# A change to a kernel

A Trainium2 kernel in raw Bass for eight cores. Each change is traced through the code before it is run; then its result is given, and at the end why.

## The inputs

The reference program's inputs, by name, type and shape, before any split over the cores:

~~~text
x: float32 [16, 512, 384]
adj: float32 [16, 512, 512]
L0_gnn_Wq: float32 [384, 384]
L0_gnn_bq: float32 [384]
L0_gnn_Wk: float32 [384, 384]
L0_gnn_bk: float32 [384]
L0_gnn_Wv: float32 [384, 384]
L0_gnn_bv: float32 [384]
L0_gnn_beta: float32 []
L1_gnn_Wl: float32 [2, 384, 384]
L1_gnn_bl: float32 [2, 384]
L1_gnn_Ws: float32 [2, 384, 384]
L1_gnn_bs: float32 [2, 384]
L1_gnn_Wr: float32 [2, 384, 384]
L1_gnn_br: float32 [2, 384]
L1_gnn_ln_w: float32 [2, 384]
L1_gnn_ln_b: float32 [2, 384]
~~~

## The kernel

This version passes the check below. Parts that the changes do not touch are left out, as marked.

~~~python
from contextlib import ExitStack
from math import sqrt
import concourse.bass as bass
from concourse import mybir
F32 = mybir.dt.float32
F16 = mybir.dt.float16
ALU = mybir.AluOpType
ACT = mybir.ActivationFunctionType
P = 128
GRAPHS, CORES = 16, 8
B, N, D = GRAPHS // CORES, 512, 384
H = 12
HD = D // H
T = N // P
C = D // P
G = P // HD
UNITS = H * T
STEPS = UNITS // G
LAYERS = 2
MATS = 3
PT_RING = 6
SP_RING = 5
W_SCALE = 16.0
SCORE_SCALE = 1.0 / (sqrt(HD) * W_SCALE * W_SCALE)
MASKED = -9000000000000000.0 / SCORE_SCALE
TEMPER = 1.0 / sqrt(D)
LN_EPS, CTX_EPS, SUM_EPS = 1e-5, 1e-12, 1e-10
BIG = 3.0e38
COPIES = 3
PACK = 16 * COPIES
WQ, WK, WV = 0, 1, 2
BV, GAIN, BETA = 0, 7, 9
MIX_WEIGHTS = range(3, 3 + MATS * LAYERS)
SPLITS = ((0, 0), (0, 1), (1, 0))
LN1, LN2, CTX = 0, 1, 2
NORMS = CTX + LAYERS
def w_mix(layer, mat):
    return 3 + MATS * layer + mat
def b_mix(layer, mat):
    return 1 + MATS * layer + mat
PER = {"h1": T, "qk": 2 * C, "v": T, "pv": STEPS, "ot": STEPS, "xt": LAYERS * T, "u": LAYERS * T,
       "pr": LAYERS * MATS * T, "wt": LAYERS * T, "cx": LAYERS * T}
SCORE_BANKS, TURN_BANKS, SIDE_BANKS = (0, 1), (2, 3), (6, 7)
LATE_BANKS = (4, 5)
WIDE_BANKS = SCORE_BANKS + LATE_BANKS
AHEAD = 2
EXP_AHEAD = 0
WARM_FIRST, WARM_BETWEEN = 12, 1
SLOTS = {}
def put(kind, b, *slots, first=0):
    for k, slot in enumerate(slots):
        SLOTS[kind, b, first + k] = slot
# ... lines 53 to 99 left out
LAGS = {
# ... lines 101 to 104 left out
}
def in_slots(engine):
    lags = LAGS.get(engine, {})
    out = {}
    for (kind, b, k), slot in sorted(SLOTS.items(), key=lambda w: (w[1] + lags.get(w[0][0], 0), w[0])):
        if engine != "pe" or kind in PER:
            slot += lags.get(kind, 0)
            n = int(slot // 1)
            out.setdefault((n, slot - n >= 0.5), []).append((kind, b, k))
    return out
# ... lines 115 to 129 left out
        table[w] = (bank, last[bank])
        last[bank], r = w, r + 1
    return table
def arrange():
    global ORDER, BANKS, SLOT_RANGE
    ORDER = {engine: in_slots(engine) for engine in ("pe", "act", "dve", "pool", "sp")}
    every = [n for order in ORDER.values() for n, _ in order]
    SLOT_RANGE = range(min(every), max(max(every), B * UNITS + 1) + 1)
    BANKS = place_banks()
arrange()
VECTOR_TAKES = [{3, 9, 10, 13, 15, 20, 22, 23, 26, 39, 41}, {6, 10, 21, 26, 34}]
ACT_DIVIDES = {(1, 0), (1, 1), (1, 2), (1, 3), (1, 5), (1, 6)}
POOL_BLOCKS = {(0, 0), (0, 2), (0, 3), (0, 6), (1, 2), (1, 3), (1, 4), (1, 6)}
POOL_MASKS = {(0, 0), (0, 1), (0, 2), (0, 3), (1, 0), (1, 1), (1, 3)}
POOL_SUMS = {(0, 0), (0, 2), (1, 0)}
VECTOR_HIGH = {(0, 2), (0, 4)}
def pieces_to(per, b, k):
    return [(bb, kk) for bb in range(b + 1) for kk in range(per if bb < b else k + 1)]
def wait_both(eng, sems, chosen, per, b, k):
    for which in range(2):
        n = sum((w in chosen) == which for w in pieces_to(per, b, k))
        if n:
            eng.wait_ge(sems[which], n)
def taken_by_vector(i, n):
    return n in VECTOR_TAKES[i]
def takes(i, n, vector):
    return sum(taken_by_vector(a, m) == vector for a in range(i + 1) for m in range(UNITS if a < i else n + 1))
def build(nc, x, adj, weights, rows, cols, beta, heads, out):
    ctx = ExitStack()
    with ctx:
        def sb(name, shape, dt=F32):
            return ctx.enter_context(nc.sbuf_tensor(name, shape, dt))
        def sem(name):
            return ctx.enter_context(nc.semaphore(name))
        w16 = sb("w16", [P, 3 + MATS * LAYERS, C, 2, D], F16)
        q_pack = sb("q_pack", [COPIES * HD, H, N], F16)
        k_pack = sb("k_pack", [COPIES * HD, H, N], F16)
        qk_split = sb("qk_split", [P, 2, 2, N], F16)
        v_nat = sb("v_nat", [P, T, D])
        h1_t = sb("h1_t", [P, 2, C, N], F16)
        ht = sb("ht", [P, 2, C, N], F16)
        x_res = sb("x_res", [P, B, T, D])
        xn = sb("xn", [P, T, D])
        maskb = sb("maskb", [P, T, N])
        adj_mix = sb("adj_mix", [P, T, N])
        sp = sb("sp", [P, SP_RING, N])
        pt = sb("pt", [P, PT_RING, N])
        u_sb = sb("u_sb", [P, T, N])
        wt = sb("wt", [P, 2, T, N], F16)
# ... lines 179 to 200 left out
        u_dia = sb("u_dia", [P, T])
        ln_st = sb("ln_st", [P, NORMS, T, 6])
        ln_mv = sb("ln_mv", [P, NORMS, T, 2])
        ln_ve = sb("ln_ve", [P, NORMS, T])
        ln_rs = sb("ln_rs", [P, NORMS, T])
        minus_half = sb("minus_half", [P, 1])
        mask_t = hs[:, :, :].rearrange("p t d -> p (t d)")[:, 0:N]
        ps = ctx.enter_context(nc.psum_tensor("ps", [P, 8, N], F32))
        filled = {k: sem(f"filled_{k}") for k in PER}
        emptied = {k: sem(f"emptied_{k}") for k in PER}
        made = sem("made")
        consts = sem("consts")
        tri_made = sem("tri_made")
        const_dma = sem("const_dma")
        bv_loaded = sem("bv_loaded")
        rows_loaded = sem("rows_loaded")
        x_loaded = [sem(f"x_loaded{t}") for t in range(T)]
        x1_loaded = sem("x1_loaded")
        w_loaded = [sem(f"w_loaded{j}") for j in range(4)]
        wv_loaded = sem("wv_loaded")
        w_hi = [sem(f"w_hi{j}") for j in range(3)]
        w_lo = [sem(f"w_lo{j}") for j in range(3)]
        w_scaled = sem("w_scaled")
        rest_loaded = [sem(f"rest_loaded{j}") for j in range(2)]
        rest_hi = [sem(f"rest_hi{j}") for j in range(2)]
# ... lines 226 to 230 left out
        scored = sem("scored")
# ... lines 232 to 255 left out
        u_norm = [sem("u_norm_dve"), sem("u_norm_act")]
        u_raw = sem("u_raw")
        pr_hi = sem("pr_hi")
        pr_lo = sem("pr_lo")
        wt_hi = sem("wt_hi")
        wd_ready = [sem("wd_ready_dve"), sem("wd_ready_pool")]
        ln_stat = [sem(f"ln_stat{k}") for k in range(NORMS)]
        ln_aggr = [sem(f"ln_aggr{k}") for k in range(NORMS)]
        ln_eps = [sem(f"ln_eps{k}") for k in range(NORMS)]
        ln_inv = [sem(f"ln_inv{k}") for k in range(NORMS)]
        ln_half = [sem(f"ln_half{k}") for k in range(NORMS)]
        ln_out = [sem(f"ln_out{k}") for k in range(NORMS)]
        relued = sem("relued")
        fin = [sem("fin_dve"), sem("fin_pool")]
        NCONST = 2
        def nodes(t):
            return slice(P * t, P * t + P)
        def by_tile(dram, b):
            return dram[b].rearrange("(t p) d -> p t d", p=P)
        def bank_of(kind, b, k):
            return ps[:, BANKS[kind, b, k][0], :]
        def by_chunk(bank):
            return bank[:, 0:D].rearrange("p (c q) -> p c q", c=C)
        def split_of(b, k):
            w, m = k % 2, k // 2
            if m == 0 or (b, m) == (1, 2):
                return qk_split[:, w, :, :]
            return wt[:, w, 0:2, :] if m == 1 else wt[:, w, 2:4, :]
        def stage_of(j):
            return j if j < 2 else 2 + j % 2
        def turn_of(j):
            return 1 if j < 2 else (j - 1) // 2
        def staged(j):
            if j < 2:
                flat = pt[:, :, :].rearrange("p r n -> p (r n)")[:, j * C * D:(j + 1) * C * D]
            else:
                flat = (u_sb, adj_mix)[j % 2][:, :, :].rearrange("p t n -> p (t n)")[:, 0:C * D]
            return flat.rearrange("p (c d) -> p c d", c=C)
        def weight_source(j):
            return weights[j].rearrange("(c p) n -> p c n", p=P)
        FIRST, REST = slice(0, P), slice(P, D)
        def wait_packed(eng, b, w, m):
            eng.wait_ge(packed[b][w][m], PACK)
        def wait_spilled(eng, b, w, m):
            eng.wait_ge(spilled[b][w][m], 16)
        def wait_taken(eng, i, n):
            for vector in range(2):
                if takes(i, n, vector):
                    eng.wait_ge(pt_ready[vector], takes(i, n, vector))
        def wait_staging_read(eng):
            for j in (WQ, WK):
                eng.wait_ge(w_lo[j], 1)
                eng.wait_ge(rest_lo[j], 1)
        def mask_block(engine, t, above):
            return engine.tensor_tensor(wd[:, above, :, t, :], wt[:, :, t, nodes(t)], tri[:, above, :, :], ALU.mult)
        block = ctx.enter_context(nc.Block())
        @block.tensor
        def _(pe):
            def take_bank(kind, b, k):
                bank, before = BANKS[kind, b, k]
                if before == "wide":
                    pe.wait_ge(masked, UNITS)
                elif before == "scores":
                    pe.wait_ge(masked, B * UNITS)
                elif before == "turned":
                    wait_taken(pe, B - 1, UNITS - 1)
                elif before:
                    pe.wait_ge(emptied[before[0]], PER[before[0]] * before[1] + before[2] + 1)
                return ps[:, bank, :]
            def split_product(dst, left, right, chunks):
                last = None
                terms = [(c, a, b) for c in chunks for a, b in SPLITS]
                for n, (c, a, b) in enumerate(terms):
                    last = nc.tensor.matmul(dst, left(c, a), right(c, b), start=(n == 0),
                                            stop=(n == len(terms) - 1))
                return last
            def turn(dst, src, tiles):
                for j in tiles:
                    last = nc.tensor.transpose(dst[:, nodes(j)], src(j), ident[:, :])
                return last
            def piece(kind, b, k):
                dst = take_bank(kind, b, k)
                if kind in ("h1", "xt"):
                    norm = LN1 if kind == "h1" else LN2 if k < T else CTX
                    if (kind, b) == ("h1", 0) and k:
                        warm(WARM_BETWEEN)
                    pe.wait_ge(ln_out[norm], T * b + k % T + 1)
                    last = turn(dst, lambda c: xn[:, k % T, nodes(c)], range(C))
                elif kind == "qk":
                    if b == 0 and k < 2:
                        pe.wait_ge(w_lo[WQ + k], 1)
                    elif b == 0 and k < 4:
                        pe.wait_ge(rest_lo[k % 2], 1)
                    for span in [nodes(t) for t in range(T)] if (b, k) == (0, 0) else [slice(0, N)]:
                        pe.wait_ge(emptied["h1"], T * b + span.stop // P)
                        last = split_product(dst[:, span], lambda c, a: w16[:, WQ + k % 2, c, a, nodes(k // 2)],
                                             lambda c, a: h1_t[:, a, c, span], range(C))
                elif kind == "v":
                    pe.wait_ge(emptied["h1"], T * b + k + 1)
                    if b == 0 and k == 0:
                        pe.wait_ge(w_lo[WV], 1)
# ... lines 357 to 392 left out
                else:
# ... lines 394 to 400 left out
                    for side, c in terms:
                        for a, bb in SPLITS:
# ... lines 403 to 405 left out
                            n += 1
                last.then_inc(filled[kind], 1)
            def group_scores(n):
                m, t = n // (G * T), n // G % T
# ... lines 410 to 412 left out
                    pe.wait_ge(masked, n)
                for a, bb in SPLITS:
                    for g in range(G):
                        rows_g = slice(HD * g, HD * g + HD)
                        last = nc.tensor.matmul(ps[:, WIDE_BANKS[g], :], split_of(0, 2 * m)[rows_g, a, nodes(t)],
                                                split_of(0, 2 * m + 1)[rows_g, bb, :], start=(a == bb), stop=(a == 1),
                                                tile_position=(HD * g, 0))
                        if a == 1:
                            last.then_inc(scored, 1)
            def scores(n):
                m, t, g = n // (G * T), n // G % T, n % G
                if n % (G * T) == 0:
                    for w in range(2):
                        wait_packed(pe, 1, w, m)
                pe.wait_ge(masked, UNITS + n - len(SCORE_BANKS) + 1)
                h = G * m + g
                nc.tensor.matmul(ps[:, SCORE_BANKS[n % len(SCORE_BANKS)], :], q_pack[:, h, nodes(t)], k_pack[:, h, :],
                                 start=True, stop=True).then_inc(scored, 1)
            def turn_probs(i, n):
                pe.wait_ge(exped, UNITS * i + n + 1)
                if n >= 2:
                    wait_taken(pe, i, n - 2)
                elif i:
                    wait_taken(pe, i - 1, UNITS + n - 2)
                turn(ps[:, TURN_BANKS[n % 2], :], lambda j: sp[:, (UNITS * i + n) % SP_RING, nodes(j)],
                     range(T)).then_inc(p_turned, 1)
            def warm(count):
                for _ in range(count):
                    last = nc.tensor.matmul(ps[:, SCORE_BANKS[0], :], tri[:, 0, 0, :],
                                            tri[:, :, :, :].rearrange("p s a q -> p (s a q)"), start=True, stop=True)
                last.then_inc(warmed, 1)
# ... lines 444 to 458 left out
        def _(act):
            def exps(i, n):
                r = (UNITS * i + n) % SP_RING
                act.wait_ge(masked, UNITS * i + n + 1)
                nc.scalar.activation(sp[:, r, :], sp[:, r, :], ACT.Exp, bias=neg_max[:, n:n + 1], scale=-1.0,
                                     accum_out=z_att[:, n:n + 1]).then_inc(exped, 1)
            def take_probs(i, n):
                if taken_by_vector(i, n):
                    return
                act.wait_ge(p_turned, UNITS * i + n + 1)
                if UNITS * i + n < PT_RING:
                    wait_staging_read(act)
                if UNITS * i + n >= PT_RING:
                    act.wait_ge(filled["pv"], STEPS * i + (n - PT_RING) // G + 1)
                nc.scalar.activation(pt[:, n % PT_RING, :], ps[:, TURN_BANKS[n % 2], :], ACT.Copy).then_inc(
                    pt_ready[0], 1)
            def step(kind, b, k):
# ... lines 476 to 486 left out
                elif kind == "ex":
                    t = k % T
                    act.wait_ge(filled["u"], PER["u"] * b + k - t + T)
                    act.wait_ge(u_shift, PER["u"] * b + k + 1)
                    nc.scalar.activation(u_sb[:, t, :], u_sb[:, t, :], ACT.Exp, bias=u_neg[:, t:t + 1],
                                         scale=TEMPER, accum_out=u_sum[:, t:t + 1]).then_inc(u_exp, 1)
                elif kind == "en" and (b, k) in ACT_DIVIDES:
                    t, due = k % T, PER["u"] * b + k + 1
                    act.wait_ge(u_inverted, due)
                    act.wait_ge(u_raw, due)
                    nc.scalar.activation(u_sb[:, t, :], u_sb[:, t, :], ACT.Copy,
                                         scale=u_inv[:, t:t + 1]).then_inc(u_norm[1], 1)
                elif kind == "fo" and (b, k) in POOL_SUMS:
                    act.wait_ge(ln_out[CTX + LAYERS - 1], T * b + k + 1)
                    nc.scalar.activation(xn[:, k, :], xn[:, k, :], ACT.Relu).then_inc(relued, 1)
                elif kind in ("h1", "xt"):
                    act.wait_ge(filled[kind], PER[kind] * b + k + 1)
                    into = h1_t if kind == "h1" else ht
                    nc.scalar.activation(into[:, 0, :, nodes(k % T)], by_chunk(bank_of(kind, b, k)), ACT.Relu).then_inc(
                        h1_hi if kind == "h1" else xt_hi, 1)
                elif kind == "qk":
                    w, m = k % 2, k // 2
                    act.wait_ge(consts, NCONST)
                    act.wait_ge(filled["qk"], PER["qk"] * b + k + 1)
                    if b and m < 2:
                        act.wait_ge(scored, G * T * (m + 1))
                    elif b:
                        wait_spilled(act, b, w, 0)
                    nc.scalar.activation(split_of(b, k)[:, 0, :], bank_of(kind, b, k), ACT.Identity,
                                         bias=col16[:, w, m:m + 1]).then_inc(qk_hi, 1)
                elif kind == "pv":
                    act.wait_ge(filled["pv"], STEPS * b + k + 1)
                    if STEPS * b + k >= 2:
                        act.wait_ge(filled["ot"], STEPS * b + k - 1)
                    nc.scalar.activation(o_t[:, k % 2, :], bank_of(kind, b, k)[:, 0:P], ACT.Copy).then_inc(
                        emptied["pv"], 1)
# ... lines 523 to 526 left out
                elif kind == "wt":
                    if (b, k) == (0, 0):
                        act.wait_ge(scored, UNITS)
                        for w in range(2):
                            wait_spilled(act, B - 1, w, 1)
                    act.wait_ge(filled["wt"], PER["wt"] * b + k + 1)
                    nc.scalar.activation(wt[:, 0, :, nodes(k % T)],
                                         bank_of(kind, b, k).rearrange("p (c q) -> p c q", c=T),
                                         ACT.Copy).then_inc(wt_hi, 1)
            def weight_hi(j):
                act.wait_ge(w_loaded[stage_of(j)], 16 * turn_of(j))
                of = slice(0, D) if j in MIX_WEIGHTS else FIRST
                nc.scalar.activation(w16[:, j, :, 0, of], staged(j)[:, :, of], ACT.Copy, scale=W_SCALE).then_inc(
                    mix_hi[0] if j in MIX_WEIGHTS else w_hi[j], 1)
            for t in range(1, T, 2):
                nc.scalar.dma_start(x_res[:, 0, t, :], by_tile(x, 0)[:, t, :]).then_inc(x_loaded[t], 16)
            nc.scalar.dma_start(col_t[:, :, :], cols).then_inc(const_dma, 16)
            nc.scalar.dma_start(beta_t[:, 0:1], beta).then_inc(const_dma, 16)
            for n in SLOT_RANGE:
                if 0 <= n + EXP_AHEAD < B * UNITS:
                    exps(*divmod(n + EXP_AHEAD, UNITS))
                for s in ORDER["act"].get((n, False), ()):
                    step(*s)
                if 0 <= n - 2 < B * UNITS:
                    take_probs(*divmod(n - 2, UNITS))
                for s in ORDER["act"].get((n, True), ()):
                    step(*s)
        @block.vector
        def _(dve):
            def mask_scores(i, n):
                t, r = n // G % T, (UNITS * i + n) % SP_RING
                if n < G * T and n % G == 0:
                    wait_both(dve, mask_ready, POOL_MASKS, T, i, t)
                if UNITS * i + n >= SP_RING:
                    dve.wait_ge(p_turned, UNITS * i + n - SP_RING + 1)
                dve.wait_ge(scored, UNITS * i + n + 1)
                bank = SCORE_BANKS[n % len(SCORE_BANKS)] if i else WIDE_BANKS[n % G]
                nc.vector.tensor_tensor_reduce(sp[:, r, :], ps[:, bank, :], maskb[:, t, :],
                                               -SCORE_SCALE, BIG, ALU.add, ALU.min,
                                               neg_max[:, n:n + 1]).then_inc(masked, 1)
            def take_probs(i, n):
                if not taken_by_vector(i, n):
                    return
                dve.wait_ge(p_turned, UNITS * i + n + 1)
                if UNITS * i + n < PT_RING:
                    wait_staging_read(dve)
                if UNITS * i + n >= PT_RING:
                    dve.wait_ge(filled["pv"], STEPS * i + (n - PT_RING) // G + 1)
                nc.vector.tensor_copy(pt[:, n % PT_RING, :], ps[:, TURN_BANKS[n % 2], :]).then_inc(pt_ready[1], 1)
            def make_mask(b, t):
                dve.wait_ge(consts, NCONST)
                dve.wait_ge(tri_made, 2)
                dve.wait_ge(mask_loaded[t], 16 * (b + 1))
                if T * b + t:
                    wait_both(dve, mask_ready, POOL_MASKS, T, *divmod(T * b + t - 1, T))
                nc.vector.tensor_scalar(mask_t, maskb[:, t, :], 0.0, MASKED, ALU.is_le,
                                        ALU.mult).then_inc(mask_half, 1)
                dve.wait_ge(mask_half, sum(w not in POOL_MASKS for w in pieces_to(T, b, t)))
                nc.vector.scalar_tensor_tensor(out=maskb[:, t, :], in0=maskb[:, t, :], scalar=beta_t[:, 1:2],
                                               in1=mask_t, op0=ALU.mult, op1=ALU.add).then_inc(mask_ready[0], 1)
            def moments(norm, b, t):
                due = T * b + t + 1
                if norm == LN1:
                    if b == 0:
                        dve.wait_ge(x_loaded[t], 16)
                    else:
                        dve.wait_ge(x1_loaded, 16)
                    src = x_res[:, b, t, :]
                elif norm == LN2:
                    dve.wait_ge(x_added, STEPS * b + STEPS - T + t + 1)
                    src = x_res[:, b, t, :]
                else:
                    dve.wait_ge(emptied["cx"], PER["cx"] * b + T * (norm - CTX) + t + 1)
                    src = xn[:, t, :]
                nc.vector.bn_stats(ln_st[:, norm, t, :], src).then_inc(ln_stat[norm], 1)
                dve.wait_ge(ln_stat[norm], due)
                nc.vector.bn_aggr(ln_mv[:, norm, t, :], ln_st[:, norm, t, :]).then_inc(ln_aggr[norm], 1)
            def normalise(norm, b, t):
                due = T * b + t + 1
                dve.wait_ge(ln_inv[norm], due)
                mean, inv = ln_mv[:, norm, t, 0:1], ln_rs[:, norm, t:t + 1]
                if norm in (LN1, LN2):
                    if norm == LN1 and b or norm == LN2 and b == 0:
                        dve.wait_ge(filled["h1"], T * (b if norm == LN2 else b - 1) + t + 1)
                        if norm == LN2:
                            dve.wait_ge(filled["h1"], B * T)
                    elif norm == LN2:
                        wait_both(dve, fin, POOL_SUMS, T, b - 1, t)
                    nc.vector.tensor_scalar(xn[:, t, :], x_res[:, b, t, :], mean, inv, ALU.subtract,
                                            ALU.mult).then_inc(ln_out[norm], 1)
                else:
                    nc.vector.scalar_tensor_tensor(out=xn[:, t, :], in0=xn[:, t, :], scalar=mean,
                                                   in1=row_t[:, GAIN + norm - CTX, :], op0=ALU.subtract,
                                                   op1=ALU.mult).then_inc(ln_half[norm], 1)
                    dve.wait_ge(ln_half[norm], due)
                    nc.vector.scalar_tensor_tensor(out=xn[:, t, :], in0=xn[:, t, :], scalar=inv,
                                                   in1=row_t[:, BETA + norm - CTX, :], op0=ALU.mult,
                                                   op1=ALU.add).then_inc(ln_out[norm], 1)
            def step(kind, b, k):
                src = bank_of(kind, b, k) if kind in PER else None
                if kind == "wr":
                    dve.wait_ge(rest_hi[k], 1)
                    nc.vector.scalar_tensor_tensor(out=w16[:, k, :, 1, REST], in0=staged(k)[:, :, REST], scalar=W_SCALE,
                                                   in1=w16[:, k, :, 0, REST], op0=ALU.mult,
                                                   op1=ALU.subtract).then_inc(rest_lo[k], 1)
                elif kind == "mk" and (b, k) not in POOL_MASKS:
                    make_mask(b, k)
                elif kind == "wm" and k not in MIX_WEIGHTS:
                    weight_lo(k)
                elif kind == "wm" and (0, k - MIX_WEIGHTS[0]) in VECTOR_HIGH:
                    dve.wait_ge(w_loaded[stage_of(k)], 16 * turn_of(k))
                    nc.vector.tensor_scalar(w16[:, k, :, 0, :], staged(k), W_SCALE, None,
                                            ALU.mult).then_inc(mix_hi[1], 1)
                elif kind == "la":
                    moments(k // T, b, k % T)
                elif kind == "lb":
                    normalise(k // T, b, k % T)
                elif kind in ("h1", "xt"):
                    t = k % T
                    dve.wait_ge(h1_hi if kind == "h1" else xt_hi, PER[kind] * b + k + 1)
                    into = h1_t if kind == "h1" else ht
                    nc.vector.scalar_tensor_tensor(out=into[:, 1, :, nodes(t)], in0=by_chunk(src), scalar=0.0,
                                                   in1=into[:, 0, :, nodes(t)], op0=ALU.max,
                                                   op1=ALU.subtract).then_inc(emptied[kind], 1)
                elif kind == "qk":
                    w, m = k % 2, k // 2
                    dve.wait_ge(qk_hi, PER["qk"] * b + k + 1)
                    nc.vector.scalar_tensor_tensor(out=split_of(b, k)[:, 1, :], in0=src, scalar=col16[:, w, m:m + 1],
                                                   in1=split_of(b, k)[:, 0, :], op0=ALU.add,
                                                   op1=ALU.subtract).then_inc(emptied["qk"], 1)
                elif kind == "v":
                    if (b, k) == (0, 0):
                        dve.wait_ge(bv_loaded, 16)
                    elif k == 0:
                        dve.wait_ge(filled["pv"], STEPS * b)
                    dve.wait_ge(filled["v"], T * b + k + 1)
                    nc.vector.scalar_tensor_tensor(out=v_nat[:, k, :], in0=src[:, 0:D], scalar=1.0 / W_SCALE,
                                                   in1=row_t[:, BV, :], op0=ALU.mult,
                                                   op1=ALU.add).then_inc(emptied["v"], 1)
                elif kind == "ot":
# ... lines 667 to 670 left out
                    if STEPS * b + k >= 2:
                        dve.wait_ge(x_added, STEPS * b + k - 1)
                    dve.wait_ge(filled["ot"], STEPS * b + k + 1)
                    nc.vector.tensor_tensor(o_n[:, k % 2, :].rearrange("p (g e) -> p g e", g=G),
                                            src[:, 0:P].rearrange("p (g e) -> p g e", g=G),
                                            rz_att[:, of].unsqueeze(2).to_broadcast([P, G, HD]),
                                            ALU.mult).then_inc(emptied["ot"], 1)
                elif kind == "u":
                    t = k % T
# ... lines 680 to 743 left out
            def weight_lo(j):
                dve.wait_ge(w_hi[j], 1)
                nc.vector.scalar_tensor_tensor(out=w16[:, j, :, 1, FIRST], in0=staged(j)[:, :, FIRST], scalar=W_SCALE,
                                               in1=w16[:, j, :, 0, FIRST], op0=ALU.mult,
                                               op1=ALU.subtract).then_inc(w_lo[j], 1)
            for n in SLOT_RANGE:
                if 0 <= n + AHEAD < B * UNITS:
# ... lines 751 to 758 left out
        def _(pool):
            def inverse_root(norm, b, t):
                due = T * b + t + 1
                pool.wait_ge(ln_aggr[norm], due)
                var, ve = ln_mv[:, norm, t, 1:2], ln_ve[:, norm, t:t + 1]
                nc.gpsimd.tensor_scalar(ve, var, LN_EPS if norm in (LN1, LN2) else CTX_EPS, 1.0, ALU.add,
                                        ALU.mult).then_inc(ln_eps[norm], 1)
                pool.wait_ge(ln_eps[norm], due)
                nc.gpsimd.tensor_tensor(ln_rs[:, norm, t:t + 1], ve, minus_half[:, :], ALU.pow).then_inc(
                    ln_inv[norm], 1)
            def split_weight(j):
                pool.wait_ge(wv_loaded, 16)
                nc.gpsimd.tensor_scalar(staged(j), staged(j), W_SCALE, 1.0, ALU.mult, ALU.mult).then_inc(w_scaled, 1)
                pool.wait_ge(w_scaled, 1)
                nc.gpsimd.tensor_copy(w16[:, j, :, 0, :], staged(j)).then_inc(w_hi[j], 1)
                pool.wait_ge(w_hi[j], 1)
                nc.gpsimd.tensor_tensor(w16[:, j, :, 1, :], staged(j), w16[:, j, :, 0, :],
                                        ALU.subtract).then_inc(w_lo[j], 1)
            def mix_weight_lo(j):
                due = j - MIX_WEIGHTS[0] + 1
                wait_both(pool, mix_hi, VECTOR_HIGH, len(MIX_WEIGHTS), 0, due - 1)
                nc.gpsimd.tensor_scalar(staged(j), staged(j), W_SCALE, 1.0, ALU.mult, ALU.mult).then_inc(mix_scaled, 1)
                pool.wait_ge(mix_scaled, due)
                nc.gpsimd.tensor_tensor(w16[:, j, :, 1, :], staged(j), w16[:, j, :, 0, :],
                                        ALU.subtract).then_inc(mix_lo, 1)
            def make_mask(b, t):
                due = sum(w in POOL_MASKS for w in pieces_to(T, b, t))
                pool.wait_ge(consts, NCONST)
                pool.wait_ge(mask_loaded[t], 16 * (b + 1))
                wait_both(pool, mask_ready, POOL_MASKS, T, *divmod(T * b + t - 1, T))
                nc.gpsimd.tensor_scalar(mask_t, maskb[:, t, :], 0.0, MASKED, ALU.is_le,
                                        ALU.mult).then_inc(mask_where, 1)
                pool.wait_ge(mask_where, due)
                nc.gpsimd.tensor_scalar(maskb[:, t, :], maskb[:, t, :], beta_t[:, 1:2], 1.0, ALU.mult,
                                        ALU.mult).then_inc(mask_scaled, 1)
                pool.wait_ge(mask_scaled, due)
                nc.gpsimd.tensor_tensor(maskb[:, t, :], maskb[:, t, :], mask_t, ALU.add).then_inc(mask_ready[1], 1)
            def step(kind, b, k):
                if kind == "wm" and k in MIX_WEIGHTS:
                    mix_weight_lo(k)
                elif kind == "mk" and (b, k) in POOL_MASKS:
                    make_mask(b, k)
                elif kind == "wv":
                    split_weight(WV)
                elif kind == "la":
                    inverse_root(k // T, b, k % T)
                elif kind == "pr" and k % MATS < 2:
                    layer, t, mat = k // (MATS * T), k % (MATS * T) // MATS, k % MATS
                    pool.wait_ge(pr_hi, 2 * T * (LAYERS * b + layer) + 2 * t + mat + 1)
                    nc.gpsimd.tensor_tensor(h16[:, mat, 1, t, :], hf[:, mat, :], h16[:, mat, 0, t, :],
                                            ALU.subtract).then_inc(pr_lo, 1)
                elif kind == "wt" and (b, k) in POOL_BLOCKS:
                    pool.wait_ge(emptied["wt"], PER["wt"] * b + k + 1)
                    mask_block(nc.gpsimd, k % T, 0)
                    mask_block(nc.gpsimd, k % T, 1).then_inc(wd_ready[1], 1)
                elif kind == "fo" and (b, k) in POOL_SUMS:
                    pool.wait_ge(relued, sum(w in POOL_SUMS for w in pieces_to(T, b, k)))
                    nc.gpsimd.tensor_tensor(x_res[:, b, k, :], x_res[:, b, k, :], xn[:, k, :], ALU.add).then_inc(
                        fin[1], 1)
                elif kind == "ot":
                    m, t = k // T, k % T
                    pool.wait_ge(emptied["ot"], STEPS * b + k + 1)
                    nc.gpsimd.tensor_tensor(x_res[:, b, t, nodes(m)], x_res[:, b, t, nodes(m)], o_n[:, k % 2, :],
                                            ALU.add).then_inc(x_added, 1)
            nc.gpsimd.memset(ident[:, :], 0.0).then_inc(made, 1)
            nc.gpsimd.memset(minus_half[:, :], -0.5).then_inc(made, 1)
            nc.gpsimd.memset(tri[:, :, :, :], 1.0).then_inc(made, 1)
            pool.wait_ge(made, 3)
            nc.gpsimd.affine_select(out=ident[:, :], in_=ident[:, :], compare_op=ALU.not_equal, fill=1.0, base=0,
                                    pattern=[[-1, P]], channel_multiplier=1).then_inc(made, 1)
            nc.gpsimd.affine_select(out=tri[:, 0, :, :], in_=tri[:, 0, :, :], compare_op=ALU.is_gt, fill=0.0, base=0,
                                    pattern=[[0, 2], [-1, P]], channel_multiplier=1).then_inc(tri_made, 1)
            nc.gpsimd.affine_select(out=tri[:, 1, :, :], in_=tri[:, 1, :, :], compare_op=ALU.is_gt, fill=0.0, base=0,
                                    pattern=[[0, 2], [1, P]], channel_multiplier=-1).then_inc(tri_made, 1)
            for n in SLOT_RANGE:
                for late in range(2):
                    for s in ORDER["pool"].get((n, bool(late)), ()):
                        step(*s)
        @block.sync
        def _(sp_q):
            def load_weight(j):
                if j > WV + 1:
                    sp_q.wait_ge(*((w_lo[WV], 1) if j == WV + 2 else (mix_lo, j - MIX_WEIGHTS[0] - 1)))
                sp_q.dma_start(staged(j), weight_source(j)).then_inc(w_loaded[stage_of(j)], 16)
            def spill(b, k):
                sp_q.wait_ge(emptied["qk"], PER["qk"] * b + k + 1)
                sp_q.dma_start(heads[b, k], split_of(b, k)).then_inc(spilled[b][k % 2][k // 2], 16)
            def pack(b, k):
                w, m = k % 2, k // 2
                sp_q.wait_ge(spilled[b][w][m], 16)
                dst = q_pack if w == 0 else k_pack
                for r, half in enumerate((0, 0, 1) if w == 0 else (0, 1, 0)):
                    sp_q.dma_start(dst[HD * r:HD * r + HD, G * m:G * m + G, :],
                                   heads[b, k, :, half, :].rearrange("(g e) n -> e g n", g=G)).then_inc(
                                       packed[b][w][m], 16)
            def load_mask(b, t):
                if b:
                    sp_q.wait_ge(masked, UNITS * (b - 1) + G * T * (C - 1) + G * (t + 1))
                sp_q.dma_start(maskb[:, t, :], by_tile(adj, b)[:, t, :]).then_inc(mask_loaded[t], 16)
            def load_adj(b):
                if b == 0:
                    sp_q.wait_ge(mix_lo, len(MIX_WEIGHTS) - 1)
                else:
                    sp_q.wait_ge(u_weighted, PER["u"] * b)
                sp_q.dma_start(adj_mix[:, :, :], by_tile(adj, b)).then_inc(adj_loaded, 16)
            def store(b, t):
                wait_both(sp_q, fin, POOL_SUMS, T, b, t)
                sp_q.dma_start(by_tile(out, b)[:, t, :], x_res[:, b, t, :]).then_inc(stored, 16)
            for t in range(0, T, 2):
                sp_q.dma_start(x_res[:, 0, t, :], by_tile(x, 0)[:, t, :]).then_inc(x_loaded[t], 16)
            for j in (WQ, WK):
                sp_q.dma_start(staged(j)[:, :, FIRST], weight_source(j)[:, :, FIRST]).then_inc(w_loaded[stage_of(j)], 16)
            load_mask(0, 0)
            sp_q.dma_start(staged(WV), weight_source(WV)).then_inc(wv_loaded, 16)
            for j in (WQ, WK):
                sp_q.dma_start(staged(j)[:, :, REST], weight_source(j)[:, :, REST]).then_inc(rest_loaded[j], 16)
            sp_q.dma_start(row_t[:, BV, :], rows[:, BV, :]).then_inc(bv_loaded, 16)
            for t in range(1, T):
                load_mask(0, t)
            def step(kind, b, k):
                if kind == "x1":
                    sp_q.dma_start(x_res[:, 1, :, :], by_tile(x, 1)).then_inc(x1_loaded, 16)
                elif kind == "rw":
                    sp_q.dma_start(row_t[:, BV + 1:, :], rows[:, BV + 1:, :]).then_inc(rows_loaded, 16)
                elif kind == "wl":
                    load_weight(k)
# ... lines 885 to 896 left out
            for b in range(B):
                for t in range(T):
                    store(b, t)
            sp_q.wait_ge(stored, 16 * B * T)
def kernel(**inputs):
    import numpy as _np
# ... lines 903 to 923 left out
    args = {k: nc.dram_tensor(k, v.shape, _mybir.dt.from_np(v.dtype), kind="ExternalInput").ap()
            for k, v in per_core[0].items()}
    out = nc.dram_tensor("out_0", (B, N, D), _mybir.dt.float32, kind="ExternalOutput").ap()
    heads = nc.dram_tensor("heads", (B, 2 * C, P, 2, N), _mybir.dt.float16, kind="Internal").ap()
# ... lines 928 to 932 left out
~~~

## The check

Each version is built for the chip and then run in the instruction-level simulator with its race detector on. The run must end, and the outputs must be finite and agree with the reference within bounds. A version can fail by a data race, a semaphore race, a deadlock, NaN or inf, wrong values, a read of memory that it has not written, or a refusal by the build. The simulator fills memory that was never written with NaN and refuses most reads of bytes that still belong to an earlier tile.

## Change 1, to the kernel above

~~~diff
--- before.py
+++ after.py
@@ -18,15 +18,16 @@
 STEPS = UNITS // G
 LAYERS = 2
 MATS = 3
-PT_RING = 6
-SP_RING = 5
+PT_RING = 8
+SP_RING = 7
+PACK_RING = 2
 W_SCALE = 16.0
 SCORE_SCALE = 1.0 / (sqrt(HD) * W_SCALE * W_SCALE)
 MASKED = -9000000000000000.0 / SCORE_SCALE
 TEMPER = 1.0 / sqrt(D)
 LN_EPS, CTX_EPS, SUM_EPS = 1e-5, 1e-12, 1e-10
 BIG = 3.0e38
-COPIES = 3
+COPIES = 4
 PACK = 16 * COPIES
 WQ, WK, WV = 0, 1, 2
 BV, GAIN, BETA = 0, 7, 9
@@ -139,6 +140,7 @@
 arrange()
 VECTOR_TAKES = [{3, 9, 10, 13, 15, 20, 22, 23, 26, 39, 41}, {6, 10, 21, 26, 34}]
 ACT_DIVIDES = {(1, 0), (1, 1), (1, 2), (1, 3), (1, 5), (1, 6)}
+POOL_NORMS = {(0, 3)}
 POOL_BLOCKS = {(0, 0), (0, 2), (0, 3), (0, 6), (1, 2), (1, 3), (1, 4), (1, 6)}
 POOL_MASKS = {(0, 0), (0, 1), (0, 2), (0, 3), (1, 0), (1, 1), (1, 3)}
 POOL_SUMS = {(0, 0), (0, 2), (1, 0)}
@@ -162,8 +164,8 @@
         def sem(name):
             return ctx.enter_context(nc.semaphore(name))
         w16 = sb("w16", [P, 3 + MATS * LAYERS, C, 2, D], F16)
-        q_pack = sb("q_pack", [COPIES * HD, H, N], F16)
-        k_pack = sb("k_pack", [COPIES * HD, H, N], F16)
+        q_pack = sb("q_pack", [COPIES * HD, PACK_RING * G, N], F16)
+        k_pack = sb("k_pack", [COPIES * HD, PACK_RING * G, N], F16)
         qk_split = sb("qk_split", [P, 2, 2, N], F16)
         v_nat = sb("v_nat", [P, T, D])
         h1_t = sb("h1_t", [P, 2, C, N], F16)
@@ -265,6 +267,7 @@
         ln_inv = [sem(f"ln_inv{k}") for k in range(NORMS)]
         ln_half = [sem(f"ln_half{k}") for k in range(NORMS)]
         ln_out = [sem(f"ln_out{k}") for k in range(NORMS)]
+        ln_out_pool = [sem(f"ln_out_pool{k}") for k in range(CTX)]
         relued = sem("relued")
         fin = [sem("fin_dve"), sem("fin_pool")]
         NCONST = 2
@@ -306,6 +309,23 @@
             for j in (WQ, WK):
                 eng.wait_ge(w_lo[j], 1)
                 eng.wait_ge(rest_lo[j], 1)
+        def by_pool(norm):
+            return {(b, k - T * norm) for b, k in POOL_NORMS if k // T == norm}
+        def wait_norm(eng, norm, b, t):
+            if norm in (LN1, LN2):
+                wait_both(eng, (ln_out[norm], ln_out_pool[norm]), by_pool(norm), T, b, t)
+            else:
+                eng.wait_ge(ln_out[norm], T * b + t + 1)
+        def normalise_input(eng, engine, done, norm, b, t):
+            eng.wait_ge(ln_inv[norm], T * b + t + 1)
+            if norm == LN1 and b or norm == LN2 and b == 0:
+                eng.wait_ge(filled["h1"], T * (b if norm == LN2 else b - 1) + t + 1)
+                if norm == LN2:
+                    eng.wait_ge(filled["h1"], B * T)
+            elif norm == LN2:
+                wait_both(eng, fin, POOL_SUMS, T, b - 1, t)
+            engine.tensor_scalar(xn[:, t, :], x_res[:, b, t, :], ln_mv[:, norm, t, 0:1], ln_rs[:, norm, t:t + 1],
+                                 ALU.subtract, ALU.mult).then_inc(done, 1)
         def mask_block(engine, t, above):
             return engine.tensor_tensor(wd[:, above, :, t, :], wt[:, :, t, nodes(t)], tri[:, above, :, :], ALU.mult)
         block = ctx.enter_context(nc.Block())
@@ -339,7 +359,7 @@
                     norm = LN1 if kind == "h1" else LN2 if k < T else CTX
                     if (kind, b) == ("h1", 0) and k:
                         warm(WARM_BETWEEN)
-                    pe.wait_ge(ln_out[norm], T * b + k % T + 1)
+                    wait_norm(pe, norm, b, k % T)
                     last = turn(dst, lambda c: xn[:, k % T, nodes(c)], range(C))
                 elif kind == "qk":
                     if b == 0 and k < 2:
@@ -425,7 +445,7 @@
                     for w in range(2):
                         wait_packed(pe, 1, w, m)
                 pe.wait_ge(masked, UNITS + n - len(SCORE_BANKS) + 1)
-                h = G * m + g
+                h = G * (m % PACK_RING) + g
                 nc.tensor.matmul(ps[:, SCORE_BANKS[n % len(SCORE_BANKS)], :], q_pack[:, h, nodes(t)], k_pack[:, h, :],
                                  start=True, stop=True).then_inc(scored, 1)
             def turn_probs(i, n):
@@ -538,10 +558,11 @@
                 of = slice(0, D) if j in MIX_WEIGHTS else FIRST
                 nc.scalar.activation(w16[:, j, :, 0, of], staged(j)[:, :, of], ACT.Copy, scale=W_SCALE).then_inc(
                     mix_hi[0] if j in MIX_WEIGHTS else w_hi[j], 1)
-            for t in range(1, T, 2):
-                nc.scalar.dma_start(x_res[:, 0, t, :], by_tile(x, 0)[:, t, :]).then_inc(x_loaded[t], 16)
             nc.scalar.dma_start(col_t[:, :, :], cols).then_inc(const_dma, 16)
             nc.scalar.dma_start(beta_t[:, 0:1], beta).then_inc(const_dma, 16)
+            nc.scalar.dma_start(x_res[:, 0, T - 1, :], by_tile(x, 0)[:, T - 1, :]).then_inc(x_loaded[T - 1], 16)
+            nc.scalar.dma_start(staged(WK)[:, :, FIRST], weight_source(WK)[:, :, FIRST]).then_inc(
+                w_loaded[stage_of(WK)], 16)
             for n in SLOT_RANGE:
                 if 0 <= n + EXP_AHEAD < B * UNITS:
                     exps(*divmod(n + EXP_AHEAD, UNITS))
@@ -602,19 +623,13 @@
                 dve.wait_ge(ln_stat[norm], due)
                 nc.vector.bn_aggr(ln_mv[:, norm, t, :], ln_st[:, norm, t, :]).then_inc(ln_aggr[norm], 1)
             def normalise(norm, b, t):
-                due = T * b + t + 1
-                dve.wait_ge(ln_inv[norm], due)
-                mean, inv = ln_mv[:, norm, t, 0:1], ln_rs[:, norm, t:t + 1]
                 if norm in (LN1, LN2):
-                    if norm == LN1 and b or norm == LN2 and b == 0:
-                        dve.wait_ge(filled["h1"], T * (b if norm == LN2 else b - 1) + t + 1)
-                        if norm == LN2:
-                            dve.wait_ge(filled["h1"], B * T)
-                    elif norm == LN2:
-                        wait_both(dve, fin, POOL_SUMS, T, b - 1, t)
-                    nc.vector.tensor_scalar(xn[:, t, :], x_res[:, b, t, :], mean, inv, ALU.subtract,
-                                            ALU.mult).then_inc(ln_out[norm], 1)
+                    if (b, T * norm + t) not in POOL_NORMS:
+                        normalise_input(dve, nc.vector, ln_out[norm], norm, b, t)
                 else:
+                    due = T * b + t + 1
+                    dve.wait_ge(ln_inv[norm], due)
+                    mean, inv = ln_mv[:, norm, t, 0:1], ln_rs[:, norm, t:t + 1]
                     nc.vector.scalar_tensor_tensor(out=xn[:, t, :], in0=xn[:, t, :], scalar=mean,
                                                    in1=row_t[:, GAIN + norm - CTX, :], op0=ALU.subtract,
                                                    op1=ALU.mult).then_inc(ln_half[norm], 1)
@@ -802,6 +817,8 @@
                     split_weight(WV)
                 elif kind == "la":
                     inverse_root(k // T, b, k % T)
+                elif kind == "lb" and (b, k) in POOL_NORMS:
+                    normalise_input(pool, nc.gpsimd, ln_out_pool[k // T], k // T, b, k % T)
                 elif kind == "pr" and k % MATS < 2:
                     layer, t, mat = k // (MATS * T), k % (MATS * T) // MATS, k % MATS
                     pool.wait_ge(pr_hi, 2 * T * (LAYERS * b + layer) + 2 * t + mat + 1)
@@ -846,9 +863,12 @@
             def pack(b, k):
                 w, m = k % 2, k // 2
                 sp_q.wait_ge(spilled[b][w][m], 16)
+                if m >= PACK_RING:
+                    sp_q.wait_ge(scored, UNITS + G * T * (m - PACK_RING + 1))
+                to = G * (m % PACK_RING)
                 dst = q_pack if w == 0 else k_pack
-                for r, half in enumerate((0, 0, 1) if w == 0 else (0, 1, 0)):
-                    sp_q.dma_start(dst[HD * r:HD * r + HD, G * m:G * m + G, :],
+                for r, half in enumerate((0, 0, 1, 1) if w == 0 else (0, 1, 0, 1)):
+                    sp_q.dma_start(dst[HD * r:HD * r + HD, to:to + G, :],
                                    heads[b, k, :, half, :].rearrange("(g e) n -> e g n", g=G)).then_inc(
                                        packed[b][w][m], 16)
             def load_mask(b, t):
@@ -864,10 +884,9 @@
             def store(b, t):
                 wait_both(sp_q, fin, POOL_SUMS, T, b, t)
                 sp_q.dma_start(by_tile(out, b)[:, t, :], x_res[:, b, t, :]).then_inc(stored, 16)
-            for t in range(0, T, 2):
+            for t in range(T - 1):
                 sp_q.dma_start(x_res[:, 0, t, :], by_tile(x, 0)[:, t, :]).then_inc(x_loaded[t], 16)
-            for j in (WQ, WK):
-                sp_q.dma_start(staged(j)[:, :, FIRST], weight_source(j)[:, :, FIRST]).then_inc(w_loaded[stage_of(j)], 16)
+            sp_q.dma_start(staged(WQ)[:, :, FIRST], weight_source(WQ)[:, :, FIRST]).then_inc(w_loaded[stage_of(WQ)], 16)
             load_mask(0, 0)
             sp_q.dma_start(staged(WV), weight_source(WV)).then_inc(wv_loaded, 16)
             for j in (WQ, WK):
~~~

### Trace

1. Hunks in order.
- Constants: `PT_RING` 6→8, `SP_RING` 5→7, new `PACK_RING = 2`, `COPIES` 3→4, so `PACK` 48→64.
- `POOL_NORMS = {(0, 3)}` is new.
- `q_pack` and `k_pack` go from [96, 12, 512] to [128, 8, 512] F16.
- Two semaphores `ln_out_pool` are added.
- Helpers `by_pool`, `wait_norm` and `normalise_input` are added.
- PE `piece` waits through `wait_norm`.
- `scores` indexes packs with `m % PACK_RING`.
- ACT preamble: constants go first, then x tile 3, then the first columns of WK.
- DVE `normalise` delegates LN1/LN2 and skips the Pool piece.
- Pool gains an `lb` step.
- `pack` gains a `scored` wait, a ring slot and a fourth copy.
- Sync preamble loads x tiles 0 to 2 and, of the first columns, WQ's only.

2. Space. Per partition, each pack was 12·512·2 = 12288 bytes and is now 8·512·2 = 8192, which frees 8192 over the two. `pt` grows by 2·2048 and `sp` by 2·2048, adding 8192. The net change is 0 bytes. A pack now has 4·32 = 128 partitions, which is the maximum allowed.

3. `pt` ring. Are slots continuous across images? 48 mod 8 = 0, so yes. Units 0 to 7 need no pv wait. n = 8 in image 0 waits `filled["pv"]` ≥ (8-8)//4+1 = 1, and step 0 reads units 0 to 3, slots 0 to 3. n = 11 also gets 1, and its slot 3 was read by step 0. n = 12 gets 2. Image 1, n = 0: 12 + (-8//4) + 1 = 11. Slot 0 last held unit 40, read by step 10, so 11 completed steps cover it. n = 4 gives 12, for unit 44. n = 47 gives 12+9+1 = 22. Unit 39 of image 1 belongs to step 9, the 22nd. The printed waits match the new size.

4. Staging in `pt`. `staged(0)` and `staged(1)` cover 2·1152 = 2304 floats of 4096, slots 0 to 4. `wait_staging_read` applies for unit < 8, so each first writer of slots 0 to 4 waits for `w_lo` and `rest_lo` of both matrices. The PE read of `pt` lies in a left-out part of `piece`.

5. `sp` ring. The writer, the exp and the transpose all use `(UNITS * i + n) % SP_RING`. Total unit 7 waits `p_turned` ≥ 1, so unit 0 in slot 0 has been read. Unit 48 (slot 6) waits 42, and unit 41 is the previous holder of slot 6. For the last, unit 95 waits 89; its slot 4 held unit 88. What of `neg_max[:, 0:1]`, rewritten by unit 48? `p_turned` ≥ 42 follows exp 41, which is later on ACT than exp 0. Both looser rings only lower wait thresholds, so they add no cycle.

6. Pack contents. q halves are (0,0,1,1) and k halves (0,1,0,1), giving hi·hi, hi·lo, lo·hi and lo·lo, each once. The fourth term is the small one left out before, so the product is more exact. Copies r = 0..3 write partitions 0 to 127, so the 128-row matmul has no unwritten row. Four DMAs add 64, and `wait_packed` asks 64. Only the full total is used, so partial engine increments do no harm.

7. Pack ring reuse. m = 0 uses columns 0:4, m = 1 uses 4:8 and m = 2 uses 0:4 again. `scores` reads G*(m%2)+g, the same columns. Can the m = 2 DMA overwrite m = 0 data still being read? It waits `scored` ≥ 48+16·1 = 64. Image 0 gives 48 increments through `group_scores`, and image 1's n = 0..15 the next 16. The increment is attached to each matmul, so it comes at completion and all reads of m = 0 are over. PE reads m = 2 at n = 32, after `wait_packed(pe, 1, w, 2)`. This is closed for data.

8. Does the new wait block the Sync queue into a cycle? Reaching 64 needs `masked` ≥ 48+15-1 = 62, and so maskb tiles 0 to 3 of image 1. Those come from `load_mask(1, t)` on the same Sync queue, which waits for `masked` ≥ 36, 40, 44 and 48. If `pack(1, 4)` stood in front of `load_mask(1, 3)`, it would hang. Mix weight loads behind the pack would matter too, if ACT needed them before unit 63. The order comes from `SLOTS` and `LAGS`, lines 53 to 104, left out and not altered. No printed line shows a cycle.
The same pack is not wanted before unit 48+32 = 80, so a late position is natural. `qk(1,4)` cannot be early either, since it reuses `qk_split` after `wait_spilled(act, b, w, 0)`, and `qk(1,2)` before it needs `scored` ≥ 32. This remains the chief risk.

9. Would a pack for image 0 break the wait? Image 0 scores read `split_of(0, ...)`, not the packs. Whether any such pack is scheduled is left out; none would be useful.

10. Norm counts. `by_pool(LN1)` = {(0,3)} and `by_pool(LN2)` is empty. PE for (0,3): 3 pieces on `ln_out[0]`, 1 on `ln_out_pool[0]`. For (0,2): 3 and none. For (1,0): 4 and 1. For (1,3): 7 and 1. DVE makes 3+4 = 7 increments and Pool 1. LN2 keeps its eight on DVE. CTX keeps the old count, and the printed ACT waiter is a CTX one.

11. Pool's normalise. It reads `x_res[:, 0, 3, :]`, with no `x_loaded[3]` wait on Pool. DVE waited for that load before `bn_stats`, then `ln_stat`, `bn_aggr`, `ln_aggr` ≥ 4; Pool waited for the last in `inverse_root`. That chain orders both x and the mean. The Trainium skill's GPSIMD page warns that consecutive Pool instructions do not synchronise the Q7 cores; here `ln_inv` ≥ 4 is waited for between the power and its use. Operands are all in SBUF, and the two [P, 1] scalars are both fp32. The subtract-multiply form is a Pool `tensor_scalar` like those already printed, with pointer scalars as in `make_mask`.

12. `xn[:, 3, :]` afterwards. PE transposes it after `ln_out_pool[0]` ≥ 1. DVE's LN1 of image 1, tile 3, waits `filled["h1"]` ≥ 4, which follows that transpose. Pool's write is therefore ordered before the overwrite. On DVE the removed waits all reappear in `normalise_input`.

13. Does Pool reach `la` 3 before `lb` 3? With equal shifted slots, the sort puts "la" before "lb". The Pool lags are left out, so only the usual statistics-then-normalise order supports it.

14. Moved loads. x tiles 0, 1 and 2 come from Sync and tile 3 from ACT, each adding 16 to its own semaphore. WQ's first columns add 16 to `w_loaded[0]` and WK's to `w_loaded[1]`, and `weight_hi` waits 16 on each. The REST loads touch other columns. `const_dma` still receives two DMAs.

15. Weighing. The `sp` ring size, pack reuse, the norm counts and the moved loads all close on printed lines; for the `pt` ring only the PE read is left out. The riskiest new access is the m = 2 pack into columns 0:4, closed by `sp_q.wait_ge(scored, UNITS + G * T * (m - PACK_RING + 1))`. Its remaining danger is a hang through unseen Sync slots. The forecast is a pass, with deadlock as the main alternative.

Verdict before the run: it passes the check (chance of passing: 77 in 100).

### Result

The version passed the check.

## Why change 1 passed

A near version failed with a data race:

~~~text
RaceCondition: Serialization hazard (Pool instruction with Q7 core 6 writing SBUF partitions 96-111 then Pool instruction with Q7 core 0 writing SBUF partitions 96-111): the earlier instruction is Pool instruction #11 and engine Pool is only synchronized with Pool instructions through #7 when the current instruction issues; two Q7 cores both reading, or both writing, the same 16 SBUF partitions at the same time can corrupt data and hang the Pool engine (seen on trn2 hardware). Make the Pool engine wait for the earlier instruction's completion before it issues the current one.
Earlier instruction:
[cut]
~~~

From that version to this one:

~~~diff
--- before.py
+++ after.py
@@ -28,5 +28,5 @@
 LN_EPS, CTX_EPS, SUM_EPS = 1e-5, 1e-12, 1e-10
 BIG = 3.0e38
-COPIES = 3
+COPIES = 4
 PACK = 16 * COPIES
 WQ, WK, WV = 0, 1, 2
@@ -165,6 +165,6 @@
             return ctx.enter_context(nc.semaphore(name))
         w16 = sb("w16", [P, 3 + MATS * LAYERS, C, 2, D], F16)
-        q_pack = sb("q_pack", [P, PACK_RING * G, N], F16)
-        k_pack = sb("k_pack", [P, PACK_RING * G, N], F16)
+        q_pack = sb("q_pack", [COPIES * HD, PACK_RING * G, N], F16)
+        k_pack = sb("k_pack", [COPIES * HD, PACK_RING * G, N], F16)
         qk_split = sb("qk_split", [P, 2, 2, N], F16)
         v_nat = sb("v_nat", [P, T, D])
@@ -213,5 +213,4 @@
         made = sem("made")
         consts = sem("consts")
-        pad_zeroed = sem("pad_zeroed")
         tri_made = sem("tri_made")
         const_dma = sem("const_dma")
@@ -444,5 +443,4 @@
                 m, t, g = n // (G * T), n // G % T, n % G
                 if n % (G * T) == 0:
-                    pe.wait_ge(pad_zeroed, 2)
                     for w in range(2):
                         wait_packed(pe, 1, w, m)
@@ -850,6 +848,4 @@
             nc.gpsimd.affine_select(out=tri[:, 1, :, :], in_=tri[:, 1, :, :], compare_op=ALU.is_gt, fill=0.0, base=0,
                                     pattern=[[0, 2], [1, P]], channel_multiplier=-1).then_inc(tri_made, 1)
-            for dst in (q_pack, k_pack):
-                nc.gpsimd.memset(dst[COPIES * HD:P, :, :], 0.0).then_inc(pad_zeroed, 1)
             for n in SLOT_RANGE:
                 for late in range(2):
@@ -872,5 +868,5 @@
                 to = G * (m % PACK_RING)
                 dst = q_pack if w == 0 else k_pack
-                for r, half in enumerate((0, 0, 1) if w == 0 else (0, 1, 0)):
+                for r, half in enumerate((0, 0, 1, 1) if w == 0 else (0, 1, 0, 1)):
                     sp_q.dma_start(dst[HD * r:HD * r + HD, to:to + G, :],
                                    heads[b, k, :, half, :].rearrange("(g e) n -> e g n", g=G)).then_inc(
~~~

The fragile place is the pack height. `COPIES * HD` is 4·32 = 128, and `pack` writes r = 0..3 with halves (0,0,1,1) and (0,1,0,1), so DMAs fill every partition the score matmul reads and Pool need not touch either pack.

The near version kept three copies, 96 partitions, in a tile of `P` rows, and filled the rest with `nc.gpsimd.memset(dst[COPIES * HD:P, :, :], 0.0)`. That operand starts at partition 96. Pool's cores are counted from the operand's start partition, so core 0 serves partitions 96-111. In an instruction starting at 0, core 6 serves them. The memset follows the three `affine_select` calls with no wait after `pool.wait_ge(made, 3)`.

The message names exactly that meeting: core 6, then core 0, both writing 96-111, with Pool synchronized only through #7 while the earlier instruction is #11. The part shown prints no source line. Core 0 on 96-111 means an operand that starts at 96, and the pad memsets are the only printed Pool instructions with one. Core 6 on 96-111 means an operand that starts at 0, and only the `affine_select` calls stand between the wait on `made` and the pad memsets. The GPSIMD page agrees that consecutive Pool instructions are no barrier between cores. With the fourth copy the memset goes, and every printed Pool compute operand starts at 0.

The trace in hindsight. The forecast was right. Step 6 decided it: four copies write partitions 0 to 127, so no unwritten row and no pad is left. Step 7 closed the ring reuse with the `scored` ≥ 64 wait. Step 11 treated Pool only as read-after-write between cores, and did not raise a start partition other than 0, which is what broke the near version. Steps 4, 8, 9 and 13 rested on left-out lines, and step 13 on the usual order. The pass settles, for the simulator, the doubts about the Sync queue order in step 8 and the Pool order in step 13. A run on a chip: not run.

To carry over. When a partition range is padded or filled by Pool from a nonzero start partition, check which core serves each 16 partitions in the neighbouring Pool instructions and whether a completion wait stands between them. Where DMAs fill the whole height instead, check that the copies times their height reach every row the matmul reads.
